# A change to a kernel

A Trainium2 kernel in raw Bass. Each change is traced through the code before it is run; then its result is given, and at the end why.

## The inputs

From the reference program:

~~~python
kernel_name = 'mk_sandwich_d1_jaxref_r4_c8e2fa'
_drawn_inputs = setup_inputs
def setup_inputs(seed: int=0):
    np.random.seed(seed)
    _w = jnp.asarray
    def _L0_attn_setup():
        import jax, jax.numpy as jnp
        import numpy as np
        B, N, D = (2, 512, 256)
        H = 16
        HD = D // H
        ROPE_BASE = 10000.0
        def _rotate_half(t):
            t = t.reshape(*t.shape[:-1], -1, 2)
            x1, x2 = (t[..., 0], t[..., 1])
            return jnp.stack((-x2, x1), axis=-1).reshape(*t.shape[:-2], -1)
        def _apply_rope(t, cos, sin):
            return t * cos + _rotate_half(t) * sin
        key = jax.random.key(seed)
        ks = jax.random.split(key, 5)
        s = 0.02
        return {'x': jax.random.normal(ks[0], (B, N, D), dtype=jnp.float32), 'qkv_w': jax.random.normal(ks[1], (3 * D, D), dtype=jnp.float32) * s, 'qkv_b': jax.random.normal(ks[2], (3 * D,), dtype=jnp.float32) * s, 'proj_w': jax.random.normal(ks[3], (D, D), dtype=jnp.float32) * s, 'proj_b': jax.random.normal(ks[4], (D,), dtype=jnp.float32) * s}
    _L0_attn_in = _L0_attn_setup()
    def _L0_ffn_setup():
        import jax, jax.numpy as jnp
        import numpy as np
        D_MODEL, D_FF, RANK = (256, 1024, 64)
        B, S = (4, 1024)
        key = jax.random.key(seed)
        ks = jax.random.split(key, 7)
        return {'x': jax.random.normal(ks[0], (B, S, D_MODEL), dtype=jnp.float32), 'U1': jax.random.normal(ks[1], (D_MODEL, RANK), dtype=jnp.float32) * 0.02, 'V1': jax.random.normal(ks[2], (RANK, D_FF), dtype=jnp.float32) * 0.02, 'b1': jnp.zeros((D_FF,), dtype=jnp.float32), 'U2': jax.random.normal(ks[3], (D_FF, RANK), dtype=jnp.float32) * 0.02, 'V2': jax.random.normal(ks[4], (RANK, D_MODEL), dtype=jnp.float32) * 0.02, 'b2': jnp.zeros((D_MODEL,), dtype=jnp.float32)}
    _L0_ffn_in = _L0_ffn_setup()
    _d = {'L0_attn_x': _L0_attn_in['x'], 'L0_attn_qkv_w': _L0_attn_in['qkv_w'], 'L0_attn_qkv_b': _L0_attn_in['qkv_b'], 'L0_attn_proj_w': _L0_attn_in['proj_w'], 'L0_attn_proj_b': _L0_attn_in['proj_b'], 'L0_ffn_U1': _L0_ffn_in['U1'], 'L0_ffn_V1': _L0_ffn_in['V1'], 'L0_ffn_b1': _L0_ffn_in['b1'], 'L0_ffn_U2': _L0_ffn_in['U2'], 'L0_ffn_V2': _L0_ffn_in['V2'], 'L0_ffn_b2': _L0_ffn_in['b2']}
    _x0 = _d['L0_attn_x']
    _d['L0_attn_x'] = jax.random.normal(jax.random.fold_in(jax.random.key(seed), 1), (8, 1024, 256), dtype=_x0.dtype)
    del _x0
    return _d
def setup_inputs(seed=0):
    import zlib
    import numpy as np
    out = dict(_drawn_inputs(seed))
    spreads = {'L0_ffn_b1': (0.0, 0.1), 'L0_ffn_b2': (0.0, 0.1)}
    factors = {'L0_ffn_U1': 3.368, 'L0_ffn_V1': 3.797}
    for name, (base, spread) in spreads.items():
        noise = np.random.default_rng([zlib.crc32(name.encode()), seed]).standard_normal(out[name].shape)
        drawn = base * np.exp(spread * noise) if base else spread * noise
        out[name] = jnp.asarray(drawn.astype(out[name].dtype))
    for name, factor in factors.items():
        out[name] = (out[name] * factor).astype(out[name].dtype)
    return out
~~~

## The kernel

This version passes the check below. Parts that the changes do not touch are left out, as marked.

~~~python
import numpy as np
import concourse.bass as bass
from concourse import mybir
from contextlib import ExitStack
class Sig:
    def __init__(self, handle):
        self.h, self.n = handle, 0
    def now(self):
        return self, self.n
class Line:
    def __init__(self):
        self.steps, self.seen = [], {}
    def wait(self, *events):
        for e in events:
            if e is None:
                continue
            sig, value = e
            if value > self.seen.get(id(sig), 0):
                self.seen[id(sig)] = value
                self.steps.append((None, sig, value))
    def do(self, fn, sig=None, inc=1):
        self.steps.append((fn, sig, inc))
        if sig is None:
            return None
        sig.n += inc
        return sig, sig.n
    def run(self, eng):
        for fn, sig, value in self.steps:
            if fn is None:
                eng.wait_ge(sig.h, value)
            else:
                ins = fn(eng)
                if sig is not None:
                    ins.then_inc(sig.h, value)
def block_kernel(nc, x, w_qkv, b_qk, b_v, w_proj, b_proj, u1, v1, b1, u2, v2, b2,
                 tab_cos, tab_sin, tri, eye, out):
    fp32, bf16, fp32r = mybir.dt.float32, mybir.dt.bfloat16, mybir.dt.float32r
    ALU, ACT, AX = mybir.AluOpType, mybir.ActivationFunctionType, mybir.AxisListType
    NB, NT, D, FF, RK = 8, 1024, 256, 1024, 64
    NG = 4 * NB
    TERMS_Q, TERMS_K = (0, 0, 0, 1, 1, 2), (0, 1, 2, 0, 1, 0)
    EPS = 1e-5
    SLOTS = 12
    LAG = 3
    LEAD = 15
    LOAD = 21
    WIDTHS = [(0, 0), (0, 1), (0, 2), (0, 3)] + [(1, j) for j in range(8)]
    MAXES = [(3, 0), (2, 0), (1, 0), (0, 0), (4, 0), (5, 0), (6, 0), (7, 0), (7, 1), (6, 1), (5, 1), (4, 1)]
    split = nc.dram_tensor("split_parts", (2, 3, 2, 16, 16, NT), bf16, kind="Internal").ap()
    mid = nc.dram_tensor("block_mid", (NB * NT, D), fp32, kind="Internal").ap()
# ... lines 51 to 53 left out
    with ExitStack() as ctx:
        def sem(name):
            return Sig(ctx.enter_context(nc.semaphore(name)))
        with ExitStack() as mem:
            def sb(name, shape, dt=fp32):
                return mem.enter_context(nc.sbuf_tensor(name, shape, dt))
            X = [sb(f"X{i}", [128, 8, D]) for i in range(3)]
            XH = sb("XH", [128, 4, D])
            XT = sb("XT", [128, 2, NT])
            EO = sb("EO", [128, 4, 512])
            TA = sb("TA", [128, 2, 512])
            TB = sb("TB", [128, 2, 512])
            PARTS = sb("PARTS", [128, 3, 4, 512], bf16)
            QK = [sb(f"QK{i}", [99, 2, 4, NT], bf16) for i in range(3)]
            V = [sb(f"V{i}", [128, 8, 16, 17]) for i in range(2)]
            PB = [sb(f"PB{i}", [128, 4, 512]) for i in range(4)]
            OT = [sb(f"OT{i}", [128, 512]) for i in range(2)]
            AT = sb("AT", [128, 8, D])
            ATT = sb("ATT", [128, 2, 512])
            Y = sb("Y", [128, 4, D])
            WQ = sb("WQ", [128, 2, 768])
            WP = sb("WP", [128, 2, D])
            BQ = sb("BQ", [128, 4])
            BQS = sb("BQS", [128, 4])
            BV = sb("BV", [128, D])
            BP = sb("BP", [128, D])
            COS = sb("COS", [128, NT])
            SIN = sb("SIN", [128, NT])
            TRI = sb("TRI", [128, 512])
            IDF = sb("IDF", [128, 128])
            IDB = sb("IDB", [128, 128], bf16)
            HALF = sb("HALF", [128, 4])
            ST = sb("ST", [128, 4, 6])
            MV = sb("MV", [128, 4, 2])
            VE = sb("VE", [128, 4])
            RS = sb("RS", [128, 4])
            NM = sb("NM", [128, 4])
            ST2 = sb("ST2", [128, 4, 6])
            MV2 = sb("MV2", [128, 4, 2])
            VE2 = sb("VE2", [128, 4])
            RS2 = sb("RS2", [128, 4])
            NM2 = sb("NM2", [128, 4])
            RC = sb("RC", [128, 4, 4])
            M = [sb(f"M{i}", [128, 4, 8]) for i in range(2)]
            MB = [sb(f"MB{i}", [128, 4, 4]) for i in range(2)]
            NR = sb("NR", [128, 32])
            NS = [sb(f"NS{i}", [128, 96], bf16) for i in range(2)]
            NSROW = [sb(f"NSROW{i}", [96, 128], bf16) for i in range(2)]
            MX = [mem.enter_context(nc.psum_tensor(f"MX{i}", [128, 512], fp32)) for i in range(3)]
            SS = [mem.enter_context(nc.psum_tensor(f"SS{i}", [128, 512], fp32)) for i in range(3)]
            PV = mem.enter_context(nc.psum_tensor("PV", [128, 512], fp32))
            MI = mem.enter_context(nc.psum_tensor("MI", [128, 512], fp32))
            pe, dve, act, pool, sp = (Line() for _ in range(5))
            s_wt = sem("s_weights")
            s_x = [sem(f"s_x{i}") for i in range(3)]
            s_cst = sem("s_consts")
            s_pv0 = sem("s_pv_zero")
            s_ln = sem("s_ln")
            s_pow = sem("s_pow")
            s_xh = sem("s_xhat")
            s_mi = sem("s_misc_pe")
            s_mia = sem("s_misc_act")
            s_miv = sem("s_misc_dve")
            s_rope = sem("s_rope")
            s_cast = sem("s_cast")
            s_out = [sem(f"s_parts{i}") for i in range(2)]
            s_ld = [sem(f"s_load{i}") for i in range(3)]
            s_sh = [sem(f"s_shift{i}") for i in range(3)]
            s_mx = sem("s_max_pe")
            s_mv = sem("s_max_dve")
            s_mc = sem("s_max_chain")
            s_st = sem("s_score_pe")
            s_ex = sem("s_exp")
            s_sel = sem("s_select")
            s_pv = sem("s_pv")
            s_ot = sem("s_out_copy")
            s_y = sem("s_y")
            s_pw2 = sem("s_pow2")
            s_res = sem("s_residual")
            s_mid = sem("s_mid")
            def dma(dst, src, sig):
                return sp.do(lambda e: e.dma_start(dst, src), sig, 16)
            dma(X[0][:, :, :], x_rows[0], s_x[0])
            for dst, src in ((IDF[:, :], eye), (WQ[:, :, :], w_qkv.rearrange("(k p) n -> p k n", p=128)),
                             (BQ[:, :], b_qk), (COS[:, :], tab_cos), (SIN[:, :], tab_sin),
                             (BV[:, :], b_v.partition_broadcast(128)), (TRI[:, :], tri),
                             (WP[:, :, :], w_proj.rearrange("(k p) n -> p k n", p=128)),
                             (BP[:, :], b_proj.partition_broadcast(128))):
                ev_w = dma(dst, src, s_wt)
            dma(X[1][:, :, :], x_rows[1], s_x[1])
            dve.do(lambda e: e.memset(HALF[:, :], -0.5), s_cst)
            for q in QK:
                dve.do(lambda e, q=q: e.memset(q[96:99, 1, :, :], 1.0), s_cst)
            for v in V:
                dve.do(lambda e, v=v: e.memset(v[:, :, :, 16:17], 1.0), s_cst)
            dve.do(lambda e: e.memset(PV[:, :], 0.0), s_pv0)
            dve.wait(ev_w)
            dve.do(lambda e: e.tensor_copy(IDB[:, :], IDF[:, :]), s_cst)
            dve.do(lambda e: e.tensor_scalar(BQS[:, 0:2], BQ[:, 0:2], 0.25, None, ALU.mult), s_cst)
            dve.do(lambda e: e.tensor_copy(BQS[:, 2:4], BQ[:, 2:4]), s_cst)
            ev_c = s_cst.now()
            for line in (pe, act, pool, sp):
                line.wait(ev_w, ev_c)
            ev = {"misc": None, "mx": [None] * 3, "pb": [None] * 4, "pair": 0}
            def normed(line_sig, stat, mv, ve, rs, nm, s_pw, src, sig):
                for j in range(4):
                    e1 = dve.do(lambda e, j=j: e.bn_stats(stat[:, j, :], src(j)), sig)
                dve.wait(e1)
                for j in range(4):
                    e1 = dve.do(lambda e, j=j: e.bn_aggr(mv[:, j, :], stat[:, j, :]), sig)
                dve.wait(e1)
                e2 = dve.do(lambda e: e.tensor_scalar(ve[:, :], mv[:, :, 1], EPS, None, ALU.add), sig)
                pool.wait(e2)
                return pool.do(lambda e: e.tensor_tensor(rs[:, :], ve[:, :], HALF[:, :], ALU.pow), s_pw)
            v_done = {}
            part_done = {}
            load_done = {}
            xt_free = {}
            def prep(b):
                xb = X[b % 3]
                cell = {}
                def ln(c):
                    def start():
                        dve.wait(cell["x"])
                        cell["pow"] = normed(None, ST, MV, VE, RS, NM, s_pow, lambda j: xb[:, 4 * c + j, :], s_ln)
                    def rest():
                        dve.wait(cell["pow"], cell.get("xh_free"))
                        e1 = dve.do(lambda e: e.scalar_tensor_tensor(
                            out=NM[:, :], in0=MV[:, :, 0], scalar=-1.0, in1=RS[:, :],
                            op0=ALU.mult, op1=ALU.mult), s_ln)
                        dve.wait(e1)
                        for j in range(4):
                            cell["xh"] = dve.do(lambda e, j=j: e.tensor_scalar(
                                XH[:, j, :], xb[:, 4 * c + j, :], RS[:, j:j + 1], NM[:, j:j + 1],
                                ALU.mult, ALU.add), s_xh)
                    return (start, None), (rest, None)
                def xt(c, k):
                    def start():
                        pe.wait(cell["xh"], ev["misc"])
                        for j in range(4):
                            fn = (lambda e, j=j: e.transpose(MI[:, 128 * j:128 * j + 128],
                                                             XH[:, j, 128 * k:128 * k + 128], IDF[:, :]))
                            cell["xh_free"] = pe.do(fn, s_mi if j == 3 else None)
                    def finish():
                        act.wait(cell["xh_free"], v_done.get(b - 1))
                        ev["misc"] = cell["xt", c] = act.do(lambda e: e.activation(
                            XT[:, k, 512 * c:512 * c + 512], MI[:, :], ACT.Copy), s_mia)
                    return start, finish
                def qk(c, m):
                    def start():
                        pe.wait(cell["xt", c], ev["misc"])
                        for k in range(2):
                            fn = (lambda e, k=k: e.matmul(
                                MI[:, :], WQ[:, k, 128 * m:128 * m + 128], XT[:, k, 512 * c:512 * c + 512],
                                start=(k == 0), stop=(k == 1)))
                            cell["qk"] = pe.do(fn, s_mi if k == 1 else None)
                    def finish():
                        act.wait(cell["qk"], ev.get(("eo", m // 2)))
                        ev["misc"] = cell["eo", m] = act.do(lambda e: e.activation(
                            EO[:, m, :], MI[:, :], ACT.Identity, bias=BQS[:, m:m + 1],
                            scale=0.25 if m < 2 else 1.0), s_mia)
                    return start, finish
                def bc(tab, c):
                    return tab[:, 512 * c:512 * c + 512].unsqueeze(1).to_broadcast([128, 2, 512])
                def rope(c, p, n):
                    pair = EO[:, 2 * p:2 * p + 2, :]
                    def start():
                        if n == 0:
                            pool.wait(cell["eo", 2 * p], cell["eo", 2 * p + 1], ev.get("rope"))
                            cell["r"] = pool.do(lambda e: e.tensor_tensor(TA[:, :, :], pair, bc(COS, c), ALU.mult), s_rope)
                        elif n == 1:
                            cell["r"] = pool.do(lambda e: e.tensor_tensor(TB[:, :, :], pair, bc(SIN, c), ALU.mult), s_rope)
                        elif n == 2:
                            pool.wait(cell["r"])
                            pool.do(lambda e: e.tensor_tensor(EO[:, 2 * p, :], TA[:, 0, :], TB[:, 1, :], ALU.subtract), s_rope)
                            ev["rope"] = cell["rr", p] = pool.do(lambda e: e.tensor_tensor(
                                EO[:, 2 * p + 1, :], TA[:, 1, :], TB[:, 0, :], ALU.add), s_rope)
                    return start, None
                def parts(c, p, n):
                    pair = EO[:, 2 * p:2 * p + 2, :]
                    def part(s):
                        return PARTS[:, s, 2 * p:2 * p + 2, :]
                    def start():
                        if n == 0:
                            dve.wait(cell["rr", p], ev.get(("parts", p)))
                            cell["c", p] = dve.do(lambda e: e.tensor_copy(part(0), pair), s_cast)
                        elif n == 1:
                            pool.wait(cell["c", p])
                            cell["c", p] = pool.do(lambda e: e.tensor_tensor(pair, pair, part(0), ALU.subtract), s_rope)
                        elif n == 2:
                            dve.wait(cell["c", p])
                            cell["c", p] = dve.do(lambda e: e.tensor_copy(part(1), pair), s_cast)
                        elif n == 3:
                            pool.wait(cell["c", p])
                            ev["eo", p] = cell["c", p] = pool.do(
                                lambda e: e.tensor_tensor(part(2), pair, part(1), ALU.subtract), s_rope)
                        else:
                            sp.wait(cell["c", p], load_done.get(4 * (b - 2) + 3), ev.get(("parts", p)))
                            for s in range(3):
                                for a in range(2):
                                    dst = split[b % 2, s, p, :, 8 * a:8 * a + 8, 512 * c:512 * c + 512]
                                    ev["parts", p] = part_done[b, p, c] = dma(
                                        dst.rearrange("h f t -> h f t"), PARTS[:, s, 2 * p + a, :], s_out[p])
                    return start, None
                def values(j0):
                    def start():
                        pe.wait(cell["xt", 0], cell["xt", 1], ev["misc"])
                        for j in (j0, j0 + 1):
                            for k in range(2):
                                fn = (lambda e, j=j, k=k: e.matmul(
                                    MI[:, 256 * (j - j0):256 * (j - j0) + 256], XT[:, k, 128 * j:128 * j + 128],
                                    WQ[:, k, 512:768], start=(k == 0), stop=(k == 1)))
                                cell["v"] = pe.do(fn, s_mi if (j, k) == (j0 + 1, 1) else None)
                        if j0 == 6:
                            v_done[b] = cell["v"]
                    def finish():
                        dve.wait(cell["v"], ev.get(("pv", b - 2)))
                        for j in (j0, j0 + 1):
                            ev["misc"] = ev["v", b] = dve.do(lambda e, j=j: e.tensor_tensor(
                                V[b % 2][:, j, :, 0:16],
                                MI[:, 256 * (j - j0):256 * (j - j0) + 256].rearrange("p (h d) -> p h d", h=16),
                                BV[:, :].rearrange("p (h d) -> p h d", h=16), ALU.add), s_miv)
                    return start, finish
                def load():
                    if b >= 2:
                        sp.wait(ev.get(("res", b - 3)))
                        dma(xb[:, :, :], x_rows[b], s_x[b % 3])
                    cell["x"] = s_x[b % 3].now()
                idle = (lambda: None, None)
                l0, l1 = ln(0), ln(1)
                units = [l0[0], idle, l0[1], idle, xt(0, 0), xt(0, 1), l1[0]]
                for c in range(2):
                    units += [qk(c, 0), qk(c, 1), rope(c, 0, 0), qk(c, 2), rope(c, 0, 1), qk(c, 3), rope(c, 0, 2)]
                    units += ([l1[1]] if c == 0 else []) + [rope(c, 1, n) for n in range(3)]
                    for n in range(5):
                        if n == 0 and c == 0:
                            units += [parts(c, 0, n), xt(1, 0), parts(c, 1, n), xt(1, 1)]
                        else:
                            units += [parts(c, 0, n), parts(c, 1, n)]
                return (load, None), units, [values(j) for j in (0, 2, 4, 6)]
            def load_group(g):
# ... lines 295 to 297 left out
                r = QK[slot]
                def rows(which, row, s0, n, same):
                    src = split[b % 2, s0, which, h0:h0 + 4, :, :].rearrange("h f t -> f h t")
                    for i in range(n):
                        if not same:
                            src = split[b % 2, s0 + i, which, h0:h0 + 4, :, :].rearrange("h f t -> f h t")
                        dma(r[row + 16 * i:row + 16 * i + 16, which, :, :], src, s_ld[slot])
                for t in range(6):
                    rows(0, 16 * t, TERMS_Q[t], 1, True)
                    rows(1, 16 * t, TERMS_K[t], 1, True)
                load_done[g] = s_ld[slot].now()
            max_ev = {}
            shift_done = {}
            def max_piece(g, s, h):
                t, part = MAXES[s]
                r = QK[g % 3]
                i = (48 * g + 4 * s + h) % 3
                k0 = 512 * part if t >= 4 else 0
                n = 512 if (t >= 4 and part == 0) else 128 * (t % 4 + 1)
                diag = t < 4 or part == 1
                pe.wait(load_done[g], ev["mx"][i])
                e1 = pe.do(lambda e: e.matmul(MX[i][:, 0:n], r[0:96, 0, h, 128 * t:128 * t + 128],
                                              r[0:96, 1, h, k0:k0 + n], start=True, stop=True), s_mx)
                dve.wait(e1, ev.get(("chain", g - 2)))
                acc = MB[g % 2][:, h, t - 4:t - 3] if part else M[g % 2][:, h, t:t + 1]
                if diag:
                    ev["mx"][i] = max_ev[g] = dve.do(lambda e: e.tensor_tensor_reduce(
                        MX[i][:, 0:n], MX[i][:, 0:n], TRI[:, 512 - n:512], 1.0, -3.0e38, ALU.add, ALU.max, acc), s_mv)
                else:
                    ev["mx"][i] = max_ev[g] = dve.do(lambda e: e.tensor_reduce(acc, MX[i][:, 0:n], AX.X, ALU.max), s_mv)
            def chain(g):
                m, mb, ns, row = M[g % 2], MB[g % 2], NS[g % 2], NSROW[g % 2]
                cell = {}
                flat = m[:, :, :].rearrange("p h t -> p (h t)")
                def start():
                    dve.wait(max_ev[g], ev.get(("ns", g - 2)))
                    e1 = dve.do(lambda e: e.tensor_tensor(m[:, :, 4:8], m[:, :, 4:8], mb[:, :, :], ALU.max), s_mc)
                    dve.wait(e1)
                    e1 = dve.do(lambda e: e.tensor_scalar(ns[:, 0:32], flat, -1.0, None, ALU.mult), s_mc)
                    dve.wait(e1)
                    e1 = ev["chain", g] = dve.do(lambda e: e.scalar_tensor_tensor(
                        out=NR[:, :], in0=flat, scalar=-1.0, in1=ns[:, 0:32], op0=ALU.mult, op1=ALU.subtract), s_mc)
                    dve.wait(e1)
                    e1 = dve.do(lambda e: e.tensor_copy(ns[:, 32:64], NR[:, :]), s_mc)
                    dve.wait(e1)
                    cell["ns"] = dve.do(lambda e: e.tensor_tensor(ns[:, 64:96], NR[:, :], ns[:, 32:64], ALU.subtract), s_mc)
                def turn():
                    pe.wait(cell["ns"], ev["misc"])
                    cell["t"] = ev["ns", g] = pe.do(lambda e: e.transpose(
                        MI[0:96, 0:64].bitcast(bf16), ns[:, :], IDB[:, :]), s_mi)
                def finish():
                    dve.wait(cell["t"], shift_done.get(g - 2))
                    ev["misc"] = e1 = dve.do(lambda e: e.tensor_copy(row[:, :], MI[0:96, 0:64].bitcast(bf16)), s_miv)
                    sp.wait(e1, ev.get(("qk", g - 3)))
                    for s in range(3):
                        shift_done[g] = dma(QK[g % 3][96 + s:97 + s, 0, :, :].rearrange("a h (t p) -> a (h t) p", p=128),
                                            row[32 * s:32 * s + 32, :], s_sh[g % 3])
                return (start, None), (turn, finish)
            st_count = [0]
            def score(g, s, h):
                c, j = WIDTHS[s]
                r, off = QK[g % 3], max(0, 128 * (j - 4 * c))
                w = 512 - off
                i = st_count[0] % 3
                st_count[0] += 1
                buf = PB[(SLOTS * g + s) % 4]
                pe.wait(shift_done[g], load_done[g], ev.get(("ss", i)))
                e1 = pe.do(lambda e: e.matmul(
                    SS[i][:, 0:w], r[0:99, 1, h, 128 * j:128 * j + 128],
                    r[0:99, 0, h, 512 * c + off:512 * c + 512], start=True, stop=True), s_st)
                if s == SLOTS - 1:
                    ev["qk", g] = e1
                act.wait(e1, ev["pb"][(SLOTS * g + s) % 4])
                ev["ss", i] = e2 = act.do(lambda e: e.activation(
                    buf[:, h, 0:w], SS[i][:, 0:w], ACT.Exp), s_ex)
                ev["p", g, s] = e2
                if h == 3 and j >= 4 * c:
                    pool.wait(e2)
                    ev["p", g, s] = pool.do(lambda e: e.affine_select(
                        buf[:, :, 0:128], buf[:, :, 0:128], pattern=[[0, 4], [1, 128]], base=0,
                        channel_multiplier=-1, compare_op=ALU.is_ge, fill=0.0), s_sel)
            ot_count = [0]
            def product(g, s):
# ... lines 381 to 386 left out
                for h in range(4):
                    e1 = pe.do(lambda e, h=h: e.matmul(
                        PV[32 * h:32 * h + 17, off:512], V[b % 2][:, j, 4 * (g % 4) + h, :], buf[:, h, 0:w],
                        start=(j == 0), stop=(j == 4 * c + 3)), s_pv if h == 3 else None)
                ev["pb"][k] = e1
                if s == SLOTS - 1 and g % 4 == 3:
                    ev["pv", b] = e1
                if j == 4 * c + 3:
                    o = OT[ot_count[0] % 2]
                    n = ot_count[0]
                    ot_count[0] += 1
                    act.wait(e1, ev.get(("ot", n - 2)))
                    e2 = ev["pvbank"] = act.do(lambda e: e.activation(o[:, :], PV[:, :], ACT.Copy), s_ot)
                    def start():
                        pe.wait(e2, ev["misc"])
                        for q in range(4):
                            ev["ot", n] = pe.do(lambda e, q=q: e.transpose(
                                MI[:, 128 * q:128 * q + 128], o[:, 128 * q:128 * q + 128], IDF[:, :]),
                                s_mi if q == 3 else None)
                    def finish():
                        v4 = MI[:, :].rearrange("p (q h d) -> p q h d", q=4, h=4)
                        dve.wait(ev["ot", n], ev.get(("att", c)))
                        e3 = dve.do(lambda e: e.reciprocal(RC[:, :, :].unsqueeze(3), v4[:, :, :, 16:17]), s_y)
                        dve.wait(e3)
                        h0 = 64 * (g % 4)
                        ev["misc"] = ev["at", b, c] = dve.do(lambda e: e.tensor_tensor(
                            AT[:, 4 * c:4 * c + 4, h0:h0 + 64].rearrange("p q (h d) -> p q h d", h=4),
                            v4[:, :, :, 0:16], RC[:, :, :].unsqueeze(3).to_broadcast([128, 4, 4, 16]), ALU.mult), s_y)
                    return start, finish
                return None
            def post(b, c):
                cell = {}
                def turn(k):
                    def start():
                        pe.wait(ev["at", b, c], ev["misc"])
                        for q in range(4):
                            cell["t"] = pe.do(lambda e, q=q: e.transpose(
                                MI[:, 128 * q:128 * q + 128], AT[:, 4 * c + q, 128 * k:128 * k + 128], IDF[:, :]),
                                s_mi if q == 3 else None)
                        ev["att", c] = cell["t"]
                    def finish():
                        act.wait(cell["t"], ev.get("attfree"))
                        ev["misc"] = cell["att"] = act.do(lambda e: e.activation(ATT[:, k, :], MI[:, :], ACT.Copy), s_mia)
                    return start, finish
                def proj(q0):
                    def start():
                        pe.wait(cell["att"], ev["misc"])
                        for q in (q0, q0 + 1):
                            for k in range(2):
                                cell["p"] = pe.do(lambda e, q=q, k=k: e.matmul(
                                    MI[:, 256 * (q - q0):256 * (q - q0) + 256], ATT[:, k, 128 * q:128 * q + 128],
                                    WP[:, k, :], start=(k == 0), stop=(k == 1)),
                                    s_mi if (q, k) == (q0 + 1, 1) else None)
                        ev["attfree"] = cell["p"]
                    def finish():
                        dve.wait(cell["p"], ev.get("yfree"))
                        for q in (q0, q0 + 1):
                            ev["misc"] = cell["y"] = dve.do(lambda e, q=q: e.tensor_tensor(
                                Y[:, q, :], MI[:, 256 * (q - q0):256 * (q - q0) + 256], BP[:, :], ALU.add), s_y)
                    return start, finish
                def norm():
                    def start():
                        dve.wait(cell["y"])
                        cell["pow"] = normed(None, ST2, MV2, VE2, RS2, NM2, s_pw2, lambda j: Y[:, j, :], s_y)
                    def rest():
                        dve.wait(cell["pow"])
                        e1 = dve.do(lambda e: e.scalar_tensor_tensor(
                            out=NM2[:, :], in0=MV2[:, :, 0], scalar=-1.0, in1=RS2[:, :],
                            op0=ALU.mult, op1=ALU.mult), s_y)
                        dve.wait(e1)
                        for j in range(4):
                            cell["y"] = dve.do(lambda e, j=j: e.tensor_scalar(
                                Y[:, j, :], Y[:, j, :], RS2[:, j:j + 1], NM2[:, j:j + 1], ALU.mult, ALU.add), s_y)
                    return (start, None), (rest, None)
                def residual(j0):
                    def start():
                        pool.wait(cell["y"])
                        ev["res", b] = pool.do(lambda e: e.tensor_tensor(
                            Y[:, j0:j0 + 2, :], Y[:, j0:j0 + 2, :], X[b % 3][:, 4 * c + j0:4 * c + j0 + 2, :], ALU.add), s_res)
                        if j0 == 2:
                            sp.wait(ev["res", b], ev.get("yfree"))
                            ev["yfree"] = dma(mid_rows[2 * b + c], Y[:, :, :], s_mid)
                    return start, None
                idle = (lambda: None, None)
                n0, n1 = norm()
                return [turn(0), turn(1), idle, proj(0), proj(2), n0, idle, n1, idle, residual(0), residual(2)]
            jobs = {}
            def plan(t, unit):
                jobs.setdefault(t, []).append(unit)
            def spread(units, t0, t1):
                for n, u in enumerate(units):
                    plan(t0 + (t1 - t0) * n // len(units), u)
            per = 4 * SLOTS
            first = []
            for b in range(NB):
                load, qk_units, v_units = prep(b)
                if b < 2:
                    first.append(load)
                else:
                    plan(per * (b - 1) - 25, load)
                if b == 0:
                    first += qk_units + v_units
                else:
                    spread(qk_units, per * (b - 1) - 20, per * (b - 1) + 23)
                    spread(v_units, per * (b - 1) + 24, per * (b - 1) + 44)
# ... lines 492 to 494 left out
            def finish():
                while pending:
                    f = pending.pop()
                    if f:
                        f()
            def run(unit):
                finish()
                unit[0]()
                pending.append(unit[1])
# ... lines 504 to 521 left out
                def filler():
                    if queue:
                        run(queue.pop(0))
# ... lines 525 to 552 left out
        with ExitStack() as mem:
            def sb(name, shape, dt=fp32):
                return mem.enter_context(nc.sbuf_tensor(name, shape, dt))
            NP = NB
            X1 = [sb(f"F_X{i}", [128, 2, 4, D]) for i in range(5)]
            FXH = [sb(f"F_XH{i}", [128, 4, D]) for i in range(4)]
            FXT = sb("F_XT", [128, 2, 512])
            FP = [sb(f"F_P{i}", [128, 512], fp32r) for i in range(4)]
            H = [sb(f"F_H{i}", [128, 2, 8, 512]) for i in range(2)]
            FQ = [sb(f"F_Q{i}", [128, 512]) for i in range(2)]
            FY = [sb(f"F_Y{i}", [128, 2, 4, D]) for i in range(2)]
# ... lines 564 to 571 left out
            IDF = sb("F_IDF", [128, 128])
            HALF = sb("F_HALF", [128, 4])
            ST = sb("F_ST", [128, 4, 6])
            MV = sb("F_MV", [128, 4, 2])
            VE = sb("F_VE", [128, 4])
            RS = sb("F_RS", [128, 4])
            NM = sb("F_NM", [128, 4])
# ... lines 579 to 584 left out
            def ps(name):
                return mem.enter_context(nc.psum_tensor(name, [128, 512], fp32))
            TP, PP, QP = ps("F_TP"), ps("F_PP"), ps("F_QP")
            GP = [ps(f"F_GP{i}") for i in range(3)]
            YP = [ps(f"F_YP{i}") for i in range(2)]
# ... lines 590 to 596 left out
            f_o = [sem(f"f_out{i}") for i in range(2)]
            def dma(dst, src, sig):
                return sp.do(lambda e: e.dma_start(dst, src), sig, 16)
            def load_x(i):
                for a in range(2):
                    e = dma(X1[i % 5][:, a, :, :], mid_rows[2 * i + a], f_x[i % 5])
                return e
# ... lines 604 to 626 left out
            def front(i, a):
# ... lines 628 to 630 left out
                def s0():
                    dve.wait(x_ev[i])
                    for j in range(4):
                        e1 = dve.do(lambda e, j=j: e.bn_stats(ST[:, j, :], xs[:, a, j, :]), f_ln)
                    dve.wait(e1)
                    for j in range(4):
                        e1 = dve.do(lambda e, j=j: e.bn_aggr(MV[:, j, :], ST[:, j, :]), f_ln)
                    dve.wait(e1)
                    e1 = dve.do(lambda e: e.tensor_scalar(VE[:, :], MV[:, :, 1], EPS, None, ALU.add), f_ln)
                    pool.wait(e1)
                    cell["pow"] = pool.do(lambda e: e.tensor_tensor(RS[:, :], VE[:, :], HALF[:, :], ALU.pow), f_pow)
                def s1():
                    dve.wait(cell["pow"])
                    e1 = dve.do(lambda e: e.scalar_tensor_tensor(
                        out=NM[:, :], in0=MV[:, :, 0], scalar=-1.0, in1=RS[:, :],
                        op0=ALU.mult, op1=ALU.mult), f_ln)
                    dve.wait(e1, ev.get(("t", n - 4)))
                    for j in range(4):
                        cell["xh"] = dve.do(lambda e, j=j: e.tensor_scalar(
                            FXH[n % 4][:, j, :], xs[:, a, j, :], RS[:, j:j + 1], NM[:, j:j + 1], ALU.mult, ALU.add), f_xh)
                def turn(k):
                    def f():
                        pe.wait(cell["xh"], ev.get("xt"))
                        for j in range(4):
                            ev["t"] = ev["t", n] = pe.do(lambda e, j=j: e.transpose(
                                TP[:, 128 * j:128 * j + 128], FXH[n % 4][:, j, 128 * k:128 * k + 128], IDF[:, :]),
                                f_t if j == 3 else None)
                        act.wait(ev["t"], ev.get("u1"))
                        ev["xt"] = act.do(lambda e: e.activation(FXT[:, k, :], TP[:, :], ACT.Copy), f_xt)
                    return f
                def s4():
                    pe.wait(ev["xt"], ev.get("pp"))
                    for k in range(2):
                        ev["u1"] = pe.do(lambda e, k=k: e.matmul(
                            PP[:, :], U1[:, k, :], FXT[:, k, :], start=(k == 0), stop=(k == 1)), f_u1 if k else None)
                    p = FP[n % 4]
                    dve.wait(ev["u1"], ev.get(("v1", n - 4)))
                    e1 = dve.do(lambda e: e.tensor_copy(p[:, :], PP[:, :]), f_r)
                    dve.wait(e1)
                    ev["pp"] = ev["p", n] = dve.do(lambda e: e.tensor_tensor(
                        p[64:128, :], PP[64:128, :], p[64:128, :].bitcast(fp32), ALU.subtract), f_s)
                return [s0, s1], [turn(0), turn(1), s4]
            gelus = [0]
            def up(i, a, f):
                n = 2 * i + a
                m = gelus[0] % 3
                gelus[0] += 1
                p = FP[n % 4]
                pe.wait(ev["p", n], ev.get(("g", m)))
                pe.do(lambda e: e.matmul(GP[m][:, :], V1A[:, 128 * f:128 * f + 128], p[:, :], start=True, stop=False))
                e1 = ev["v1", n] = pe.do(lambda e: e.matmul(
                    GP[m][:, :], V1B[:, 128 * f:128 * f + 128], p[:, :], start=False, stop=True), f_v1)
                act.wait(e1, ev.get(("u2", i - 2)))
                ev["g", m] = ev["h", i, f] = act.do(lambda e: e.activation(
                    H[i % 2][:, a, f, :], GP[m][:, :], ACT.Gelu_apprx_tanh, bias=B1[:, f:f + 1]), f_g)
            def down(i, f):
                pe.wait(ev["h", i, f], ev.get("q"))
                for a in range(2):
                    e1 = pe.do(lambda e, a=a: e.matmul(
                        QP[64 * a:64 * a + 64, :], U2[:, f, :], H[i % 2][:, a, f, :], start=(f == 0), stop=(f == 7)),
                        f_u2 if (f, a) == (7, 1) else None)
                if f == 7:
                    ev["u2", i] = e1
                    dve.wait(e1, ev.get(("v2", i - 2)))
                    ev["q"] = ev["q", i] = dve.do(lambda e: e.tensor_copy(FQ[i % 2][:, :], QP[:, :]), f_q)
            def back(i):
                cell = {}
                y = FY[i % 2]
                def rows(j):
                    def f():
                        pe.wait(ev["q", i], ev.get(("yp", j % 2)))
                        e1 = ev["v2", i] = pe.do(lambda e: e.matmul(
                            YP[j % 2][:, :], FQ[i % 2][:, 128 * j:128 * j + 128], V2[:, :], start=True, stop=True), f_v2)
                        dve.wait(e1, ev.get(("o", i - 2)))
                        ev["yp", j % 2] = cell["y"] = dve.do(lambda e: e.tensor_tensor(
                            y[:, :, j, :], YP[j % 2][:, :].rearrange("p (a d) -> p a d", a=2),
                            B2[:, :].unsqueeze(1).to_broadcast([128, 2, D]), ALU.add), f_y)
                    return f
                def n0():
                    dve.wait(cell["y"])
                    for r in range(8):
                        e1 = dve.do(lambda e, r=r: e.bn_stats(ST2[:, r, :], y[:, r // 4, r % 4, :]), f_yn)
                    dve.wait(e1)
                    for r in range(8):
                        e1 = dve.do(lambda e, r=r: e.bn_aggr(MV2[:, r, :], ST2[:, r, :]), f_yn)
                    dve.wait(e1)
                    e1 = dve.do(lambda e: e.tensor_scalar(VE2[:, :], MV2[:, :, 1], EPS, None, ALU.add), f_yn)
                    pool.wait(e1)
                    cell["pow"] = pool.do(lambda e: e.tensor_tensor(RS2[:, :], VE2[:, :], HALF2[:, :], ALU.pow), f_p2)
                def n1():
                    dve.wait(cell["pow"])
                    e1 = dve.do(lambda e: e.scalar_tensor_tensor(
                        out=NM2[:, :], in0=MV2[:, :, 0], scalar=-1.0, in1=RS2[:, :],
# ... lines 724 to 731 left out
                    for a, e2 in ((0, cell["n"]), (1, e1)):
                        pool.wait(e2)
                        e3 = pool.do(lambda e, a=a: e.tensor_tensor(
                            y[:, a, :, :], y[:, a, :, :], X1[i % 5][:, a, :, :], ALU.add), f_res)
# ... lines 736 to 747 left out
            for i in range(NP + 2):
                f = {a: fronts.get((i + 1, a), ([], nothing * 3))[1] for a in range(2)}
                n = {a: fronts.get((i + 2, a), (nothing * 2, []))[0] for a in range(2)}
                b = back(i - 2) if i >= 2 else nothing * 6
                todo = [b[0], f[0][0], b[1], n[0][0], f[0][1], b[2], n[0][1], f[0][2],
                        b[3], n[1][0], f[1][0], b[4], n[1][1], f[1][1], b[5], f[1][2]]
# ... lines 754 to 761 left out
            with nc.Block() as block:
                block.sync(sp.run)
                block.tensor(pe.run)
                block.vector(dve.run)
                block.scalar(act.run)
                block.gpsimd(pool.run)
def kernel(**inputs):
    import concourse.bacc as _bacc
# ... lines 770 to 772 left out
    H, HD, N = 16, 16, 1024
    def pairs(w):
        return [w.reshape(H, HD // 2, 2, -1)[:, :, p].reshape(128, -1) for p in range(2)]
    w, bias = a["L0_attn_qkv_w"], a["L0_attn_qkv_b"]
    rows = pairs(w[0:256]) + pairs(w[256:512]) + [w[512:768]]
    cols = pairs(bias[0:256]) + pairs(bias[256:512])
    freq = (np.float32(1.0) / np.power(np.float32(10000.0), np.arange(0, HD, 2, dtype=np.float32) / np.float32(HD))).astype(np.float32)
    angle = (np.arange(N, dtype=np.float32)[:, None] * freq[None, :]).astype(np.float32)
    tri = np.zeros((128, 512), np.float32)
    tri[:, 384:] = np.where(np.arange(128)[None, :] > np.arange(128)[:, None], np.float32(-3.0e38), np.float32(0))
    given = {
        "x": a["L0_attn_x"],
        "w_qkv": np.concatenate(rows, 0).T,
        "b_qk": np.concatenate(cols, 1),
        "b_v": bias[512:768],
        "w_proj": a["L0_attn_proj_w"].T,
        "b_proj": a["L0_attn_proj_b"],
        "u1": a["L0_ffn_U1"],
        "v1": a["L0_ffn_V1"],
        "b1": a["L0_ffn_b1"].reshape(8, 128).T,
        "u2": a["L0_ffn_U2"],
        "v2": a["L0_ffn_V2"],
        "b2": a["L0_ffn_b2"],
        "tab_cos": np.tile(np.cos(angle).T.astype(np.float32), (H, 1)),
        "tab_sin": np.tile(np.sin(angle).T.astype(np.float32), (H, 1)),
        "tri": tri,
        "eye": np.eye(128, dtype=np.float32),
    }
    arrays, args = {}, []
    for name, v in given.items():
        v = np.ascontiguousarray(v)
        arrays[name] = v
        args.append(nc.dram_tensor(name, v.shape, mybir.dt.from_np(v.dtype), kind="ExternalInput").ap())
    out = nc.dram_tensor("out", (8, 1024, 256), mybir.dt.float32, kind="ExternalOutput").ap()
# ... lines 807 to 810 left out
~~~

## The check

Each version is built for the chip and then run in the instruction-level simulator with its race detector on. The run must end, and the outputs must be finite and agree with the reference within bounds. A version can fail by a data race, a semaphore race, a deadlock, NaN or inf, wrong values, a read of memory that it has not written, or a refusal by the build. The simulator fills memory that was never written with NaN and refuses most reads of bytes that still belong to an earlier tile.

## Change 1, to the kernel above

~~~diff
--- before.py
+++ after.py
@@ -75,7 +75,8 @@
             WP = sb("WP", [128, 2, D])
             BQ = sb("BQ", [128, 4])
             BQS = sb("BQS", [128, 4])
-            BV = sb("BV", [128, D])
+            BV = sb("BV", [128, 2])
+            BVW = sb("BVW", [128, 2, 128])
             BP = sb("BP", [128, D])
             COS = sb("COS", [128, NT])
             SIN = sb("SIN", [128, NT])
@@ -128,6 +129,7 @@
             s_pv = sem("s_pv")
             s_ot = sem("s_out_copy")
             s_y = sem("s_y")
+            s_yn = sem("s_ynorm")
             s_pw2 = sem("s_pow2")
             s_res = sem("s_residual")
             s_mid = sem("s_mid")
@@ -136,7 +138,7 @@
             dma(X[0][:, :, :], x_rows[0], s_x[0])
             for dst, src in ((IDF[:, :], eye), (WQ[:, :, :], w_qkv.rearrange("(k p) n -> p k n", p=128)),
                              (BQ[:, :], b_qk), (COS[:, :], tab_cos), (SIN[:, :], tab_sin),
-                             (BV[:, :], b_v.partition_broadcast(128)), (TRI[:, :], tri),
+                             (BV[:, :], b_v), (TRI[:, :], tri),
                              (WP[:, :, :], w_proj.rearrange("(k p) n -> p k n", p=128)),
                              (BP[:, :], b_proj.partition_broadcast(128))):
                 ev_w = dma(dst, src, s_wt)
@@ -151,6 +153,13 @@
             dve.do(lambda e: e.tensor_copy(IDB[:, :], IDF[:, :]), s_cst)
             dve.do(lambda e: e.tensor_scalar(BQS[:, 0:2], BQ[:, 0:2], 0.25, None, ALU.mult), s_cst)
             dve.do(lambda e: e.tensor_copy(BQS[:, 2:4], BQ[:, 2:4]), s_cst)
+            e1 = dve.do(lambda e: e.tensor_copy(BVW[:, :, :], BV[:, :].unsqueeze(2).to_broadcast([128, 2, 128])), s_cst)
+            pe.wait(e1, ev_w)
+            for k in range(2):
+                e1 = pe.do(lambda e, k=k: e.matmul(MI[:, 0:D], BVW[:, k, :], WP[:, k, :],
+                                                   start=(k == 0), stop=(k == 1)), s_mi if k else None)
+            dve.wait(e1)
+            dve.do(lambda e: e.tensor_tensor(BP[:, :], MI[:, 0:D], BP[:, :], ALU.add), s_cst)
             ev_c = s_cst.now()
             for line in (pe, act, pool, sp):
                 line.wait(ev_w, ev_c)
@@ -177,15 +186,15 @@
                         dve.wait(cell["x"])
                         cell["pow"] = normed(None, ST, MV, VE, RS, NM, s_pow, lambda j: xb[:, 4 * c + j, :], s_ln)
                     def rest():
-                        dve.wait(cell["pow"], cell.get("xh_free"))
+                        dve.wait(cell["pow"])
                         e1 = dve.do(lambda e: e.scalar_tensor_tensor(
                             out=NM[:, :], in0=MV[:, :, 0], scalar=-1.0, in1=RS[:, :],
                             op0=ALU.mult, op1=ALU.mult), s_ln)
-                        dve.wait(e1)
+                        act.wait(e1, cell.get("xh_free"))
                         for j in range(4):
-                            cell["xh"] = dve.do(lambda e, j=j: e.tensor_scalar(
-                                XH[:, j, :], xb[:, 4 * c + j, :], RS[:, j:j + 1], NM[:, j:j + 1],
-                                ALU.mult, ALU.add), s_xh)
+                            cell["xh"] = act.do(lambda e, j=j: e.activation(
+                                XH[:, j, :], xb[:, 4 * c + j, :], ACT.Identity,
+                                scale=RS[:, j:j + 1], bias=NM[:, j:j + 1]), s_xh)
                     return (start, None), (rest, None)
                 def xt(c, k):
                     def start():
@@ -267,12 +276,10 @@
                         if j0 == 6:
                             v_done[b] = cell["v"]
                     def finish():
-                        dve.wait(cell["v"], ev.get(("pv", b - 2)))
-                        for j in (j0, j0 + 1):
-                            ev["misc"] = ev["v", b] = dve.do(lambda e, j=j: e.tensor_tensor(
-                                V[b % 2][:, j, :, 0:16],
-                                MI[:, 256 * (j - j0):256 * (j - j0) + 256].rearrange("p (h d) -> p h d", h=16),
-                                BV[:, :].rearrange("p (h d) -> p h d", h=16), ALU.add), s_miv)
+                        act.wait(cell["v"], ev.get(("pv", b - 2)))
+                        ev["misc"] = ev["v", b] = act.do(lambda e: e.activation(
+                            V[b % 2][:, j0:j0 + 2, :, 0:16],
+                            MI[:, :].rearrange("p (j h d) -> p j h d", j=2, h=16), ACT.Copy), s_mia)
                     return start, finish
                 def load():
                     if b >= 2:
@@ -346,8 +353,8 @@
                     cell["t"] = ev["ns", g] = pe.do(lambda e: e.transpose(
                         MI[0:96, 0:64].bitcast(bf16), ns[:, :], IDB[:, :]), s_mi)
                 def finish():
-                    dve.wait(cell["t"], shift_done.get(g - 2))
-                    ev["misc"] = e1 = dve.do(lambda e: e.tensor_copy(row[:, :], MI[0:96, 0:64].bitcast(bf16)), s_miv)
+                    act.wait(cell["t"], shift_done.get(g - 2))
+                    ev["misc"] = e1 = act.do(lambda e: e.activation(row[:, :], MI[0:96, 0:64].bitcast(bf16), ACT.Copy), s_mia)
                     sp.wait(e1, ev.get(("qk", g - 3)))
                     for s in range(3):
                         shift_done[g] = dma(QK[g % 3][96 + s:97 + s, 0, :, :].rearrange("a h (t p) -> a (h t) p", p=128),
@@ -453,10 +460,11 @@
                         e1 = dve.do(lambda e: e.scalar_tensor_tensor(
                             out=NM2[:, :], in0=MV2[:, :, 0], scalar=-1.0, in1=RS2[:, :],
                             op0=ALU.mult, op1=ALU.mult), s_y)
-                        dve.wait(e1)
+                        act.wait(e1)
                         for j in range(4):
-                            cell["y"] = dve.do(lambda e, j=j: e.tensor_scalar(
-                                Y[:, j, :], Y[:, j, :], RS2[:, j:j + 1], NM2[:, j:j + 1], ALU.mult, ALU.add), s_y)
+                            cell["y"] = act.do(lambda e, j=j: e.activation(
+                                Y[:, j, :], Y[:, j, :], ACT.Identity,
+                                scale=RS2[:, j:j + 1], bias=NM2[:, j:j + 1]), s_yn)
                     return (start, None), (rest, None)
                 def residual(j0):
                     def start():
@@ -784,7 +792,7 @@
         "x": a["L0_attn_x"],
         "w_qkv": np.concatenate(rows, 0).T,
         "b_qk": np.concatenate(cols, 1),
-        "b_v": bias[512:768],
+        "b_v": bias[512:768].reshape(2, 128).T,
         "w_proj": a["L0_attn_proj_w"].T,
         "b_proj": a["L0_attn_proj_b"],
         "u1": a["L0_ffn_U1"],
~~~

### Trace

1. The hunks in order.
 - `BV` shrinks to `[128, 2]` and `BVW` `[128, 2, 128]` is added.
 - A semaphore `s_yn` is added.
 - The load of `BV` changes from a broadcast to a plain `b_v`.
 - A prologue copies `BV` into `BVW`, runs two matmuls into `MI[:, 0:D]`, and adds the result into `BP`.
 - In `ln`, the four writes of `XH` move from the vector queue to the scalar queue. The waits on `e1` and `xh_free` move with them.
 - In `values`, the eviction of `MI` into `V` moves to the scalar engine, without the bias, signalling `s_mia`.
 - In `chain`, the copy `MI` to `NSROW` moves to the scalar engine, signalling `s_mia`.
 - In `norm`, the four writes of `Y` move to the scalar engine, signalling `s_yn`.
 - On the host, `b_v` becomes `[128, 2]`.

2. Space in the attention scope, bytes per partition.
 - `X` 24576, `XH` 4096, `XT` 8192, `EO` 8192, `TA` and `TB` 8192, `PARTS` 12288, `QK` 49152, `V` 17408, `PB` 32768: 164864.
 - `OT` 4096, `AT` 8192, `ATT` 4096, `Y` 4096, `WQ` 6144, `WP` 2048: 193536.
 - Biases and tables before the change: 32 + 2048 + 8192 + 2048 + 768 gives 206624.
 - The small statistics tiles, `M`, `MB`, `NR`, `NS`, `NSROW` add 1840: 208464.
 - The change adds 8 bytes net. The Trainium skill's SBUF page puts the usable size at about 208 KiB, 212992 bytes, so about 4.5 KB remain, which small alignment padding does not use up.

3. Is the prologue ordered and correct? `dve.wait(ev_w)` precedes the copy that reads `BV`. `pe.wait(e1, ev_w)` covers `BVW` and `WP`. The second matmul increments `s_mi`, and `dve.wait(e1)` precedes the read of `MI`. The add into `BP` raises `s_cst` before `ev_c = s_cst.now()`, and all four other queues wait for `ev_c`. So the first later use of `MI` by the tensor engine follows that read. Each of `s_cst` and `s_mi` has a single incrementing engine.

4. Does the folded bias give the same value? `b_v[p, k]` is `bias[512 + 128k + p]`, and `WP[p, k, n]` is row `128k + p` of the transposed projection weight. The matmul with `BVW[:, k, :]` constant over its last index puts bias times weight in every output row. Each attention row is divided by its own sum through the ones column `16:17`, so a constant added to V passes through unchanged. The algebra holds, up to rounding.

5. The `values` eviction: the input is `MI` viewed as `[128, 2, 16, 16]`, and the output is `V[b % 2][:, j0:j0 + 2, :, 0:16]`, the same counts. It waits for `cell["v"]` and for `("pv", b - 2)`. `ev["misc"]` passes the bank on to the next tensor-engine user, which waits for it. The column of ones was written before `ev_c`. The consumer's wait lies in `product`, partly left out, but the published event `ev["v", b]` is the new one.

6. The `chain` copy: the scalar engine reads bf16 from PSUM at offset 0. The PSUM page limits only writes to 4-byte dtypes, so the read is legal. `act.wait(cell["t"], shift_done.get(g - 2))` keeps the earlier DMA out of `row`, and `sp.wait(e1, ...)` orders the new DMA.

7. The `norm` hunk: `RS2` and `NM2` are now read on the scalar queue. Could the next `post` overwrite them early? Its `n0` follows its `proj`, whose `finish` has `dve.wait(cell["p"], ev.get("yfree"))`. `yfree` is the DMA issued after `ev["res", b]`, and the residual had `pool.wait(cell["y"])`, the last scalar write on `s_yn`. Both residual halves wait for that same last value. So the next vector write of `NM2`, and the power on the Pool queue which waits for the vector engine, come after the scalar reads. This one is safe.

8. The `ln` hunk has the same shape; does an equivalent chain exist? `RS` and `NM` are single tiles, shared by both chunks and all blocks. Readers now: `act.do(... activation(XH[:, j, :], ..., scale=RS[:, j:j + 1], bias=NM[:, j:j + 1]), s_xh)`. Writers: the Pool power in `normed`, and the vector `scalar_tensor_tensor` in `rest`.

9. Hand run for b = 0. The unit order is `l0[0], idle, l0[1], idle, xt(0, 0), xt(0, 1), l1[0]`.
 - `l0[0]`: vector issues 4 `bn_stats`, 4 `bn_aggr` and one add, taking `s_ln` to 9. Pool waits for 9 and writes `RS`; `s_pow` = 1.
 - `l0[1]`: vector waits `s_pow` ≥ 1 and writes `NM`; `s_ln` = 10. Scalar waits `s_ln` ≥ 10 and issues four activations, `s_xh` 1 to 4.
 - `xt(0, 0)` and `xt(0, 1)`: the tensor engine waits `s_xh` ≥ 4, and scalar copies `MI` to `XT`. The vector and Pool queues receive nothing.
 - `l1[0]`: vector does `dve.wait(cell["x"])`, the same DMA event as before, already in `seen`. It then issues its nine instructions with waits only on `s_ln`, up to 19. Pool does `pool.wait(e2)` with `s_ln` ≥ 19 and writes `RS` again.

10. Is there any edge from the four activations to this second Pool write? The Pool queue up to here has waited only for `ev_w`, `ev_c` and `s_ln`. The vector queue has waited for weights, x, `s_ln`, `s_pow` and the prologue's `s_mi` value 1, which precedes the activations. Nothing on either queue waits for `s_xh`, or for an `s_mi` or `s_mia` value raised after the activations. Before the change the readers of `RS` stood on the vector queue, ahead of the `bn_stats` whose chain released the Pool write. With the readers moved, that order is gone: Pool writes `RS` while scalar may still read it for chunk 0. The overview page says engines run in parallel and synchronize only through semaphores.

11. `NM` has the same gap. In `l1[1]` vector now waits only for `cell["pow"]`; the `xh_free` wait, which implied that the `XH` writes were done, has moved to scalar. So the write of `NM` for chunk 1 has no wait of its own behind the chunk 0 activations. The lines that run the list `first` (504 to 521) are left out, but `xt` needs `cell["xh"]` already set, so the printed unit order likely stands.

12. Does the missing edge need an unlucky schedule? The two accesses are unordered by any semaphore on every run, so a detector that follows ordering finds it in the first block. If the write lands first, chunk 0 would be scaled by chunk 1's `RS`, which would give wrong values afterwards.

13. Weighing: space, prologue, `values`, `chain` and `norm` close. The `RS` tile, written by Pool and read by scalar with no order between them, is met first, followed by `NM`. The forecast is a data race.

Verdict before the run: it fails with a data race (chance of passing: 4 in 100).

### Result

The version failed with a data race.

~~~text
RaceCondition: Single-core race (core 0)
WRITE(RS) without proper synchronization with prior op READ(RS) which is Activation instruction #1, but this WRITE is only synchronized with Activation instructions through #0.
Prior Instruction I-14629 : ACT Activation wait:S[s_ln]>=10 out=[dt.float32@XH_set:[[1024, 128], [1, 256]]] in=[dt.float32@X0_set:[[2048, 128], [1, 256]], dt.float32@NM_set:[[4, 128], [1, 1]], dt.float32@RS_set:[[4, 128], [1, 1]], 0] func=ActivationFunctionType.Identity  update:S[s_xhat]++1
Current Instruction I-18756 :  PL TensorTensor wait:S[s_ln]>=19 out=[dt.float32@RS_set:[[4, 128], [1, 4]]] in=[dt.float32@VE_set:[[4, 128], [1, 4]], dt.float32@HALF_set:[[4, 128], [1, 4]]] op=AluOpType.pow  update:S[s_pow]++1
~~~

## Trying a fix

Step 10 found it: Pool's RS write at s_ln >= 19 has no order after the s_xhat activations admitted at s_ln >= 10. Step 11's NM gap is the same slip. One vector wait on the last XH activation, before each chunk's statistics, orders both writes, across blocks too.

~~~diff
--- before.py
+++ after.py
@@ -184,5 +184,5 @@
                 def ln(c):
                     def start():
-                        dve.wait(cell["x"])
+                        dve.wait(cell["x"], ev.get("xhat"))
                         cell["pow"] = normed(None, ST, MV, VE, RS, NM, s_pow, lambda j: xb[:, 4 * c + j, :], s_ln)
                     def rest():
@@ -193,5 +193,5 @@
                         act.wait(e1, cell.get("xh_free"))
                         for j in range(4):
-                            cell["xh"] = act.do(lambda e, j=j: e.activation(
+                            ev["xhat"] = cell["xh"] = act.do(lambda e, j=j: e.activation(
                                 XH[:, j, :], xb[:, 4 * c + j, :], ACT.Identity,
                                 scale=RS[:, j:j + 1], bias=NM[:, j:j + 1]), s_xh)
~~~

For chunk 1 of block 0 the vector queue waits for s_xhat 4 before its statistics. Pool's power inherits that order through s_ln 19, and the NM write follows on the vector queue. The event is always recorded earlier, so the wait should add no cycle, and no space is used. The remaining risk is an order that the moved evictions lost at left-out lines, or a later race hidden by this one. Chance of passing: 86 in 100.

The patched version passed the check.

The patched version passed the check, though it was not run on a chip. The patch cures the fault and keeps every hunk's purpose, but orders more than needed: `bn_stats`, `bn_aggr` and the `VE` add touch neither `RS` nor `NM`, yet now wait as well, which gives up their overlap with the activations. One wait before Pool's power would do, since the `NM` write waits for `cell["pow"]`. The forecast's "always recorded earlier" fails for block 0, chunk 0: `ev.get("xhat")` is None there and no wait is needed.

## Why change 1 failed

The deciding rule, from the Trainium skill's overview page, is that engines run in parallel and are ordered only by semaphores. In the passing kernel the readers were `dve.do` instructions, issued ahead of the increments that release the Pool write, so that wait covered them too. A chip is exposed as well: chunk 0 rows could be scaled with chunk 1's `RS`. How often is not known.

The trace in hindsight. Steps 9 and 10 decided it, and they hold. Step 8's list of readers is incomplete: the vector `scalar_tensor_tensor` also reads `RS`, and the power's wait covers it because it raised `s_ln` to 10. The total of 208464 bytes in step 2 recounts, with about 4,400 left after the 8 added.

The `NM` gap of step 11 follows from the printed unit order, but no message named it; the patched version closes it with the same vector wait. Step 5 leaned on `product`. Steps 7 and 11, and the try's claim that its wait holds across blocks, leaned on the left-out scheduling lines. The patched version keeps the prologue, `values`, `chain` and `norm` hunks as they stood, so its pass agrees with the conclusions of steps 3 to 7, though it tests no hunk alone.

To carry over. When readers of a tile that is written again move to another engine's queue, check that each later writer of those bytes, on every engine, is ordered after the new readers, by its own wait, through a chain of waits, or, in the readers' own queue, by a wait or an explicit drain. The old order may have rested only on the readers' place in a queue.
